# A change to a kernel

A Trainium2 kernel in raw Bass. Each change is traced through the code before it is run; then its result is given, and at the end why.

## The inputs

From the reference program:

~~~python
kernel_name = 'mk_xattn_ffn_d1_seqx_r2_7a18c0'
~~~

The reference program's inputs, by name, type and shape:

~~~text
x: float32 [16, 512, 512]
ctx_1024: float32 [16, 77, 512]
mask_Bx1xSxS2_ik0: int32 [16, 1, 512, 77]
L0_xattn_w_q: float32 [512, 512]
L0_xattn_b_q: float32 [512]
L0_xattn_w_k: float32 [512, 512]
L0_xattn_b_k: float32 [512]
L0_xattn_w_v: float32 [512, 512]
L0_xattn_b_v: float32 [512]
L0_xattn_w_out: float32 [512, 512]
L0_xattn_b_out: float32 [512]
L0_ffn_ln_gamma: float32 [512]
L0_ffn_ln_beta: float32 [512]
L0_ffn_fc1_q: int32 [512, 2048]
L0_ffn_fc1_scales: float32 [4, 2048]
L0_ffn_fc1_bias: float32 [2048]
L0_ffn_fc2_q: int32 [2048, 512]
L0_ffn_fc2_scales: float32 [16, 512]
L0_ffn_fc2_bias: float32 [512]
~~~

## The kernel

This version passes the check below. Parts that the changes do not touch are left out, as marked.

~~~python
from contextlib import ExitStack
import concourse.bass as bass
from concourse import mybir
F32 = mybir.dt.float32
F32R = mybir.dt.float32r
I32 = mybir.dt.int32
ALU = mybir.AluOpType
ACT = mybir.ActivationFunctionType
AX = mybir.AxisListType
P = 128
HI, LO = 0, 1
PASSES = ((HI, HI), (HI, LO), (LO, HI))
BATCH, SEQ, DM = 16, 512, 512
KEYS = 77
HEADS, DK = 16, 32
FF = 2048
EPS = 1e-5
ZERO_POINT = 128.0
SCALE = float(DK) ** -0.5
MASKED = -1.0e30
TT = SEQ // P
KT = DM // P
HG = P // DK
GK = HG * KEYS
NF = FF // P
CUTS = (0, 103, 206, GK)
CTX = BATCH * KEYS
# ... lines 28 to 34 stand in the diff
        for j in range(HG):
            a, b = max(CUTS[t], j * KEYS), min(CUTS[t + 1], (j + 1) * KEYS)
            if a < b:
                out.append((t, a - CUTS[t], a - j * KEYS, b - a, j))
    return out
def wait(eng, sem, value):
    if isinstance(value, int) and value <= 0:
        return
    eng.wait_ge(sem, value)
def by_parity(b, par):
    return b - par if par else b
def one(ap, b):
    return ap[b:b + 1] if isinstance(b, int) else ap[bass.ds(b, 1)]
def keys_and_values(nc, outer, ctxT, wT, b_k, b_v, k_dram, v_dram, w_q, w_o, k_diag, v_diag):
# ... lines 49 to 51 left out
    with ExitStack() as ctx:
        def sb(name, shape, dt=F32):
            return ctx.enter_context(nc.sbuf_tensor(name, shape, dt))
        def sem(name):
            return ctx.enter_context(nc.semaphore(name))
        raw = [sb(f"w_raw{i}", [P, KT, DM]) for i in range(2)]
        ctx_raw = [sb(f"ctx_raw{i}", [P, KT, CHUNK]) for i in range(2)]
        w_k = sb("w_k", [P, 2, KT, DM], F32R)
        w_v = sb("w_v", [P, 2, KT, DM], F32R)
        ctx_s = sb("ctx_split", [P, 2, KT, CTX], F32R)
        bk = sb("bk_col", [P, KT])
        bv = sb("bv_row", [P, DM])
        k_out = [sb(f"k_out{i}", [P, 2, CHUNK], F32R) for i in range(2)]
        v32 = [sb(f"v32_{i}", [P, DM]) for i in range(2)]
        v_out = [sb(f"v_out{i}", [P, 2, DM], F32R) for i in range(2)]
        bank = [ctx.enter_context(nc.psum_tensor(f"kv_bank{i}", [P, 512], F32)) for i in range(4)]
        split_to = [w_k, w_v, w_q, w_o]
        factor = [1.0, 1.0, SCALE, 1.0]
        w_in = [sem(f"w_in{i}") for i in range(4)]
        c_in = [sem(f"ctx_in{i}") for i in range(NC)]
        bias_in = sem("kv_bias_in")
        w_hi, w_lo = sem("kv_w_hi"), sem("kv_w_lo")
        c_hi, c_lo = sem("ctx_hi"), sem("ctx_lo")
        full = sem("kv_full")
        k_hi, k_lo = sem("k_hi"), sem("k_lo")
        v_sum, v_hi, v_lo = sem("v_sum"), sem("v_hi"), sem("v_lo")
        k_kept = [sem(f"k_kept{i}") for i in range(2)]
        v_kept = [sem(f"v_kept{i}") for i in range(2)]
        block = ctx.enter_context(nc.Block())
        NK = NC * KT
        @block.sync
        def _(sp):
            def load_w(i):
                sp.dma_start(raw[i % 2][:, :, :], wT[i].rearrange("(k p) n -> p k n", p=P)).then_inc(w_in[i], 16)
# ... lines 86 to 92 left out
            sp.dma_start(bv[:, :], b_v.partition_broadcast(P)).then_inc(bias_in, 16)
# ... lines 94 to 122 left out
        def _(act):
            def hi_w(i):
                act.wait_ge(w_in[i], 16)
                nc.scalar.activation(split_to[i][:, HI, :, :], raw[i % 2][:, :, :], ACT.Copy,
                                     scale=factor[i]).then_inc(w_hi, 1)
            def hi_ctx(c):
                act.wait_ge(c_in[c], 16)
                nc.scalar.activation(ctx_s[:, HI, :, c * CHUNK:(c + 1) * CHUNK], ctx_raw[c % 2][:, :, :],
                                     ACT.Copy).then_inc(c_hi, 1)
# ... lines 132 to 138 left out
            for n in range(NK):
# ... lines 140 to 143 left out
                nc.scalar.activation(k_out[n % 2][:, HI, :], bank[n % 4][:, 0:CHUNK], ACT.Identity,
                                     bias=bk[:, g:g + 1]).then_inc(k_hi, 1)
                if n in (4, 8):
                    hi_w(1 + n // 4)
            for r, (row, rows) in enumerate(ROWS):
# ... lines 149 to 151 left out
                nc.scalar.activation(v_out[r % 2][0:rows, HI, :], v32[r % 2][0:rows, :], ACT.Copy).then_inc(v_hi, 1)
        @block.vector
        def _(dve):
            def lo_w(i):
                dve.wait_ge(w_hi, i + 1)
                nc.vector.scalar_tensor_tensor(
                    out=split_to[i][:, LO, :, :], in0=raw[i % 2][:, :, :], scalar=factor[i],
                    in1=split_to[i][:, HI, :, :].bitcast(F32), op0=ALU.mult, op1=ALU.subtract).then_inc(w_lo, 1)
            def lo_ctx(c):
                dve.wait_ge(c_hi, c + 1)
                cols = slice(c * CHUNK, (c + 1) * CHUNK)
                nc.vector.tensor_tensor(ctx_s[:, LO, :, cols], ctx_raw[c % 2][:, :, :],
                                        ctx_s[:, HI, :, cols].bitcast(F32), ALU.subtract).then_inc(c_lo, 1)
# ... lines 165 to 170 left out
            for n in range(NK):
                g = n % KT
                dve.wait_ge(k_hi, n + 1)
                nc.vector.scalar_tensor_tensor(
                    out=k_out[n % 2][:, LO, :], in0=bank[n % 4][:, 0:CHUNK], scalar=bk[:, g:g + 1],
                    in1=k_out[n % 2][:, HI, :].bitcast(F32), op0=ALU.add, op1=ALU.subtract).then_inc(k_lo, 1)
                if n in (4, 8):
                    lo_w(1 + n // 4)
            def lo_v(r):
                rows = ROWS[r][1]
                dve.wait_ge(v_hi, r + 1)
                nc.vector.tensor_tensor(v_out[r % 2][0:rows, LO, :], v32[r % 2][0:rows, :],
                                        v_out[r % 2][0:rows, HI, :].bitcast(F32), ALU.subtract).then_inc(v_lo, 1)
            for r, (row, rows) in enumerate(ROWS):
                dve.wait_ge(full, NK + r + 1)
                wait(dve, v_lo, r - 1)
                nc.vector.tensor_tensor(v32[r % 2][0:rows, :], bank[(NK + r) % 4][0:rows, :], bv[0:rows, :],
                                        ALU.add).then_inc(v_sum, 1)
# ... lines 189 to 192 left out
        def _(pe):
            for n in range(NK):
# ... lines 195 to 201 left out
                for i, (s, m) in enumerate(PASSES):
                    for k in range(KT):
                        mm = nc.tensor.matmul(bank[n % 4][:, 0:CHUNK], w_k[:, s, k, g * P:(g + 1) * P],
                                              ctx_s[:, m, k, c * CHUNK:(c + 1) * CHUNK],
                                              start=(i == 0 and k == 0), stop=(i == 2 and k == KT - 1))
                mm.then_inc(full, 1)
            pe.wait_ge(w_lo, 2)
            for r, (row, rows) in enumerate(ROWS):
# ... lines 210 to 213 left out
                for i, (s, m) in enumerate(PASSES):
                    for k in range(KT):
                        mm = nc.tensor.matmul(bank[(NK + r) % 4][0:rows, :], ctx_s[:, s, k, row:row + rows],
# ... lines 217 to 241 left out
def attention(nc, x, mask, b_q, b_o, ident_dram, k_dram, v_dram, x2_dram, w_q, w_o, k_diag, v_diag):
    with ExitStack() as ctx:
        def sb(name, shape, dt=F32):
            return ctx.enter_context(nc.sbuf_tensor(name, shape, dt))
        def sem(name):
            return ctx.enter_context(nc.semaphore(name))
        ident = sb("ident", [P, P])
# ... lines 249 to 270 left out
        bias = sb("bias", [P, 2, TT, KEYS])
        score = ctx.enter_context(nc.psum_tensor("score", [P, TT, 512], F32))
        work = [ctx.enter_context(nc.psum_tensor(f"work{i}", [P, 512], F32)) for i in range(2)]
        tbank = [ctx.enter_context(nc.psum_tensor(f"tbank{i}", [P, 512], F32)) for i in range(2)]
        const_in = sem("const_in")
# ... lines 276 to 279 left out
        half_set, ln_own, var_done, rstd_done, ln_done, xn_done = (
            sem(n) for n in ("half_set", "ln_own", "var_done", "rstd_done", "ln_done", "xn_done"))
# ... lines 282 to 284 left out
        x_hi, q_hi, a_hi = sem("x_hi"), sem("q_hi"), sem("a_hi")
# ... lines 286 to 288 left out
        def run(eng, start, body, end):
            start()
            body(0, 0)
            body(1, 1)
            with eng.Fori(1, BATCH // 2 - 1) as pair:
                body(pair * 2, 0)
                body(pair * 2 + 1, 1)
            body(BATCH - 2, 0)
            body(LAST, 1)
            end()
        def exists(b):
            return not isinstance(b, int) or 0 <= b < BATCH
# ... lines 301 to 365 left out
            def end():
                store_x2(LAST - 1, 3)
                for t in range(TT):
                    load_res(LAST, t)
                for t in range(TT):
                    store_x2(LAST, t)
                for t in range(TT):
                    sp.wait_ge(x2_out[t], 16 * BATCH)
# ... lines 374 to 376 left out
            def finish_ln(b):
                if exists(b):
                    pool.wait_ge(var_done, b * 2 + 2)
                    wait(pool, xn_done, b * TT)
                    nc.gpsimd.tensor_tensor(rstd[:, :], var_eps[:, :], minus_half[:, :], ALU.pow).then_inc(rstd_done, 1)
                    pool.wait_ge(rstd_done, b + 1)
                    nc.gpsimd.tensor_tensor(shift[:, :], neg_mean[:, :], rstd[:, :], ALU.mult).then_inc(ln_done, 1)
# ... lines 384 to 410 left out
            def end():
                for t in range(TT):
                    add_bo(LAST, t)
# ... lines 414 to 455 left out
            def a_his(b, par, g):
                if exists(b):
                    act.wait_ge(work_full, ordinal(f"V{g}", b) + 1)
                    if g == 0 and exists(b - 2):
                        act.wait_ge(work_full, ordinal("O3", b - 2) + 1)
                    nc.scalar.activation(aT[:, par, HI, g, :], work[bank_of(f"V{g}", b)][:, :],
                                         ACT.Copy).then_inc(a_hi, 1)
# ... lines 463 to 498 left out
            def end():
                a_his(LAST, 1, 3)
            run(act, start, body, end)
        @block.vector
        def _(dve):
            def token_stats(b, tiles):
                if exists(b):
                    if tiles[0] == 0:
                        dve.wait_ge(x_in, b * 16 + 16)
                        wait(dve, ln_done, b)
                    for t in tiles:
                        nc.vector.bn_stats(stats[:, t, :], x_sb[:, t, :]).then_inc(ln_own, 1)
# ... lines 511 to 540 left out
            def a_los(b, par, g):
                if exists(b):
                    dve.wait_ge(a_hi, b * KT + (g + 1))
                    nc.vector.tensor_tensor(aT[:, par, LO, g, :], work[bank_of(f"V{g}", b)][:, :],
                                            aT[:, par, HI, g, :].bitcast(F32), ALU.subtract).then_inc(work_free, 1)
# ... lines 546 to 602 left out
            def body(b, par):
# ... lines 604 to 637 left out
            def end():
                project(LAST - 1, 3)
                a_los(LAST, 1, 3)
                for t in range(TT):
                    project(LAST, t)
            run(dve, start, body, end)
        @block.tensor
        def _(pe):
            def free_bank(what, b):
                wait(pe, work_free, ordinal(what, b) - 1)
                return work[bank_of(what, b)]
            def free_tile_bank(what, b):
                wait(pe, t_lo, ordinal(what, b) - 1)
                return tbank[bank_of(what, b)]
            def transpose_x(b, k):
                if exists(b):
                    if k == 0:
                        pe.wait_ge(xn_done, b * TT + TT)
                    to = free_tile_bank(f"A{k}", b)
                    for t in range(TT):
                        mm = nc.tensor.transpose(to[:, t * P:(t + 1) * P], x_sb[:, t, k * P:(k + 1) * P],
                                                 ident[:, :])
                    mm.then_inc(t_full, 1)
            def queries(b, g):
                if exists(b):
                    to = free_bank(f"Q{g}", b)
                    if g == 0:
                        pe.wait_ge(t_lo, ordinal("A3", b) + 1)
                    for i, (s, m) in enumerate(PASSES):
                        for k in range(KT):
                            mm = nc.tensor.matmul(to[:, :], w_q[:, s, k, g * P:(g + 1) * P], xT[:, m, k, :],
                                                  start=(i == 0 and k == 0), stop=(i == 2 and k == KT - 1))
                    mm.then_inc(work_full, 1)
            def scores(b, par, g):
                if exists(b):
                    pe.wait_ge(work_free, ordinal(f"Q{g}", b) + 1)
                    if g == 0:
                        pe.wait_ge(k_in[par], by_parity(b, par) * (8 * HG) + 16 * HG)
                    wait(pe, masked, b * KT + g)
                    for t in range(TT):
                        for i, (s, m) in enumerate(PASSES):
                            mm = nc.tensor.matmul(score[:, t, 0:GK], qT[:, g % 2, s, t * P:(t + 1) * P],
                                                  k_diag[:, par, m * KT + g, :], start=(i == 0), stop=(i == 2))
                    mm.then_inc(score_full, 1)
            def transpose_p(b, g, t):
                if t == 0:
                    pe.wait_ge(normed, b * KT + (g + 1))
                to = free_tile_bank(f"T{g}{t}", b)
                for tt in range(TT):
                    mm = nc.tensor.transpose(to[0:CUTS[t + 1] - CUTS[t], tt * P:(tt + 1) * P],
                                             prob[:, g, tt, CUTS[t]:CUTS[t + 1]], ident[:, :])
                mm.then_inc(t_full, 1)
            def weigh_values(b, par, g):
                if exists(b):
                    to = free_bank(f"V{g}", b)
                    pe.wait_ge(t_lo, ordinal(f"T{g}2", b) + 1)
                    if g == 0:
                        pe.wait_ge(v_in[par], (by_parity(b, par) + 2) * (8 * len(value_pieces())))
                    for t in range(3):
                        n = CUTS[t + 1] - CUTS[t]
                        for i, (s, m) in enumerate(PASSES):
                            mm = nc.tensor.matmul(to[:, :], v_diag[0:n, par, t, s * KT + g, :],
                                                  pT[0:n, g % 2, m, t, :],
                                                  start=(t == 0 and i == 0), stop=(t == 2 and i == 2))
                    mm.then_inc(work_full, 1)
            def project(b, par, t):
                if exists(b):
                    to = free_bank(f"O{t}", b)
                    if t == 0:
                        pe.wait_ge(work_free, ordinal("V3", b) + 1)
                    for i, (s, m) in enumerate(PASSES):
                        for g in range(KT):
                            mm = nc.tensor.matmul(to[:, :], aT[:, par, s, g, t * P:(t + 1) * P], w_o[:, m, g, :],
                                                  start=(i == 0 and g == 0), stop=(i == 2 and g == KT - 1))
                    mm.then_inc(work_full, 1)
            def start():
                pe.wait_ge(const_in, 48)
# ... lines 715 to 725 left out
            def body(b, par):
# ... lines 727 to 746 left out
                        weigh_values(b, par, g - 1)
            def end():
                project(LAST - 1, 0, 3)
                weigh_values(LAST, 1, 3)
                for t in range(TT):
                    project(LAST, 1, t)
            run(pe, start, body, end)
def feed_forward(nc, x2_dram, out, ident_dram, gamma, beta, q1, s1, b1, q2, s2, b2):
    with ExitStack() as ctx:
        def sb(name, shape, dt=F32):
# ... lines 757 to 779 stand in the diff
        carrier = sb("carrier3", [P, 2])
        h_scale, h_shift = rstds[:, 1, :], sb("h_shift", [P, TT])
        u_scale, u_shift = sb("u_scale", [P, TT]), sb("u_shift", [P, TT])
        y = sb("y", [P, 2, SEQ])
# ... lines 784 to 809 stand in the diff
            body(1, 1)
            with eng.Fori(1, BATCH // 2 - 1) as pair:
                body(pair * 2, 0)
                body(pair * 2 + 1, 1)
            body(BATCH - 2, 0)
            body(LAST, 1)
            end()
        def exists(b):
# ... lines 818 to 829 stand in the diff
                if exists(b):
                    if exists(b - 2):
                        sp.wait_ge(out_kept[par], by_parity(b, par) * (8 * TT))
                    sp.dma_start(x2[:, par, :, :], one(x2_dram, b).rearrange("o (t p) n -> (o p) t n", p=P)
                                 ).then_inc(x2_in[par], 16)
            def store(b, par):
                if exists(b):
                    for t in range(TT):
                        sp.wait_ge(out_ready, b * TT + (t + 1))
# ... lines 839 to 868 stand in the diff
                    store(b - 1, 1 - par)
                    load_x2(b + 1, 1 - par)
            def end():
                store(LAST, 1)
                for i in range(2):
                    sp.wait_ge(out_kept[i], 8 * TT * BATCH)
            run(sp, start, body, end)
        @block.gpsimd
        def _(pool):
            def residual(b, par):
                if exists(b):
                    for t in range(TT):
                        pool.wait_ge(r_done, b * TT + (t + 1))
                        nc.gpsimd.tensor_tensor(x2[:, par, t, :], x2[:, par, t, :], b2_half[:, :],
                                                ALU.add).then_inc(res_done, 1)
            def finish_ln(b):
                if exists(b):
                    pool.wait_ge(var_done, b * 3 + 3)
                    wait(pool, r_done, b * TT)
                    nc.gpsimd.tensor_tensor(rstds[:, :, :], var_eps[:, :, :], minus_half[:, :, :],
                                            ALU.pow).then_inc(rstd_done, 1)
                    pool.wait_ge(rstd_done, b + 1)
                    nc.gpsimd.tensor_tensor(h_shift[:, :], neg_mean[:, :], h_scale, ALU.mult).then_inc(ln_done, 1)
# ... lines 892 to 1001 stand in the diff
                        nc.vector.bn_aggr(mv[:, t, :], stats[:, t, :]).then_inc(own, 1)
                    mean, var = mv[:, :, 0], mv[:, :, 1]
                    dve.wait_ge(own, b * 8 + 8)
                    nc.vector.tensor_scalar(var_eps[:, 0, :], var, EPS, None, ALU.add).then_inc(var_done, 1)
# ... lines 1006 to 1081 stand in the diff
            def transpose_h(b, k):
# ... lines 1083 to 1119 stand in the diff
                    pe.wait_ge(w2_lo, f + 1)
                for t in range(TT):
                    if f == 0 and exists(b - 1):
                        pe.wait_ge(out_ready, b * TT + (t - 3))
                    for i, (s, m) in enumerate(PASSES):
                        mm = nc.tensor.matmul(acc[:, t, :], a[:, f % 2, s, t * P:(t + 1) * P], w2[:, m, f, :],
# ... lines 1126 to 1150 stand in the diff
              out):
    k_dram = nc.dram_tensor("k_kept_dram", (BATCH, P, 2, KT, KEYS), F32R, kind="Internal").ap()
    v_dram = nc.dram_tensor("v_kept_dram", (CTX, 2 * DM), F32R, kind="Internal").ap()
    x2_dram = nc.dram_tensor("x2_kept_dram", (BATCH, SEQ, DM), F32, kind="Internal").ap()
    with ExitStack() as ctx:
        w_q = ctx.enter_context(nc.sbuf_tensor("w_q", [P, 2, KT, DM], F32R))
        w_o = ctx.enter_context(nc.sbuf_tensor("w_o", [P, 2, KT, DM], F32R))
        k_diag = ctx.enter_context(nc.sbuf_tensor("k_diag", [P, 2, 2 * KT, GK], F32R))
        v_diag = ctx.enter_context(nc.sbuf_tensor("v_diag", [P, 2, 3, 2 * KT, P], F32R))
        keys_and_values(nc, ctx, ctxT, (wkT, wvT, wqT, woT), b_k, b_v, k_dram, v_dram, w_q, w_o, k_diag, v_diag)
        attention(nc, x, mask, b_q, b_o, ident, k_dram, v_dram, x2_dram, w_q, w_o, k_diag, v_diag)
    feed_forward(nc, x2_dram, out, ident, gamma, beta, q1, s1, b1, q2, s2, b2)
def kernel(x, ctx_1024, mask_Bx1xSxS2_ik0, L0_xattn_w_q, L0_xattn_b_q, L0_xattn_w_k, L0_xattn_b_k, L0_xattn_w_v,
           L0_xattn_b_v, L0_xattn_w_out, L0_xattn_b_out, L0_ffn_ln_gamma, L0_ffn_ln_beta, L0_ffn_fc1_q,
           L0_ffn_fc1_scales, L0_ffn_fc1_bias, L0_ffn_fc2_q, L0_ffn_fc2_scales, L0_ffn_fc2_bias):
    import numpy as np
    import concourse.bacc as bacc
    from concourse.bass_utils import run_bass_kernel_spmd
    def column(v):
        return np.asarray(v).reshape(-1, P).T
    arrays = {
        "x": x,
        "ctxT": np.asarray(ctx_1024).reshape(CTX, DM).T,
        "mask": np.asarray(mask_Bx1xSxS2_ik0).reshape(BATCH, SEQ, KEYS),
        "wqT": np.asarray(L0_xattn_w_q).T,
        "b_q": column(L0_xattn_b_q),
        "wkT": np.asarray(L0_xattn_w_k).T,
        "b_k": column(L0_xattn_b_k),
        "wvT": np.asarray(L0_xattn_w_v).T,
        "b_v": L0_xattn_b_v,
        "woT": np.asarray(L0_xattn_w_out).T,
        "b_o": L0_xattn_b_out,
        "identity": np.eye(P, dtype=np.float32),
# ... lines 1184 to 1190 stand in the diff
        "fc2_bias": L0_ffn_fc2_bias,
    }
    nc = bacc.Bacc("TRN2", target_bir_lowering=False, num_devices=1)
    given, args = {}, []
    for name, a in arrays.items():
        a = np.ascontiguousarray(a)
        given[f"in_{name}"] = a
        args.append(nc.dram_tensor(f"in_{name}", a.shape, mybir.dt.from_np(a.dtype), kind="ExternalInput").ap())
    out = nc.dram_tensor("out_x", (BATCH, SEQ, DM), F32, kind="ExternalOutput").ap()
    xattn_ffn(nc, *args, out)
    return run_bass_kernel_spmd(nc, [given], core_ids=[0]).results[0]["out_x"]
~~~

## The check

Each version is built for the chip and then run in the instruction-level simulator with its race detector on. The run must end, and the outputs must be finite and agree with the reference within bounds. A version can fail by a data race, a semaphore race, a deadlock, NaN or inf, wrong values, a read of memory that it has not written, or a refusal by the build. The simulator fills memory that was never written with NaN and refuses most reads of bytes that still belong to an earlier tile.

## Change 1, to the kernel above

~~~diff
--- before.py
+++ after.py
@@ -28,7 +28,6 @@
 CHUNK_B = 4
 CHUNK = CHUNK_B * KEYS
 LAST = BATCH - 1
-STAGED = 3
 def value_pieces():
     out = []
     for t in range(3):
@@ -757,23 +756,22 @@
             return ctx.enter_context(nc.sbuf_tensor(name, shape, dt))
         def sem(name):
             return ctx.enter_context(nc.semaphore(name))
-        hT = [sb("hT0", [P, 2, KT, SEQ], F32R)]
-        stage_at = nc.sbuf_base
-        hT.append(sb("hT1", [P, 2, KT, SEQ], F32R))
-        h = sb("h", [P, TT, DM])
-        def staged(name, n, dt):
-            return [nc.alloc_sbuf_tensor_at(f"{name}{i}", [P, 512], dt, offset=stage_at + 2048 * (4 * i + n))
-                    for i in range(STAGED)]
-        q1_sb, q2_sb = staged("q1_sb", 0, I32), staged("q2_sb", 1, I32)
-        w1_f, w2_f = staged("w1_f", 2, F32), staged("w2_f", 3, F32)
-        w1 = sb("w1", [P, 2, KT, FF], F32R)
+        ident = sb("ident3", [P, P])
+        w1_at = nc.sbuf_base
+        w1 = sb("w1", [P, KT, FF], F32R)
+        w1_codes = nc.alloc_sbuf_tensor_at("w1_codes", [P, KT, FF], I32, offset=w1_at)
+        w2_at = nc.sbuf_base
         w2 = sb("w2", [P, 2, NF, DM], F32R)
-        ident = sb("ident3", [P, P])
+        w2_codes = nc.alloc_sbuf_tensor_at("w2_codes", [P, 2, NF, DM], I32, offset=w2_at)
+        w2_f = nc.alloc_sbuf_tensor_at("w2_f", [P, 2, NF, DM], F32, offset=w2_at)
+        hT = [sb(f"hT{i}", [P, 2, KT, SEQ], F32R) for i in range(2)]
         gam, bet = sb("gamma_col", [P, KT]), sb("beta_col", [P, KT])
-        b1_in = sb("b1_in", [P, NF])
-        b1_all, b1_half = sb("b1_all", [P, NF]), sb("b1_half", [P, NF])
+        s1_col = sb("s1_col", [P, KT, NF])
+        b1_col = sb("b1_col", [P, NF])
         b2_half = sb("b2_half", [P, DM])
         x2 = sb("x2", [P, 2, TT, DM])
+        h = sb("h", [P, TT, DM])
+        h_f = sb("h_f", [P, 2, SEQ])
         stats, mv = sb("stats3", [P, TT, 6]), sb("mv3", [P, TT, 2])
         var_eps, rstds = sb("var_eps3", [P, 2, TT]), sb("rstds", [P, 2, TT])
         neg_mean, minus_half = sb("neg_mean3", [P, TT]), sb("minus_half3", [P, 2, TT])
@@ -784,26 +782,26 @@
         th = sb("th", [P, 2, SEQ])
         a = sb("a", [P, 2, 2, SEQ], F32R)
         acc = ctx.enter_context(nc.psum_tensor("acc", [P, TT, 512], F32))
-        f_bank = [ctx.enter_context(nc.psum_tensor(f"f_bank{i}", [P, 512], F32)) for i in range(2)]
-        h_bank = [ctx.enter_context(nc.psum_tensor(f"h_bank{i}", [P, 512], F32)) for i in range(2)]
+        g_bank = [ctx.enter_context(nc.psum_tensor(f"g_bank{k}", [P, 512], F32)) for k in range(KT)]
         const_in, b2_done = sem("const_in3"), sem("b2_done")
-        w_in = [sem(f"w_in3_{i}") for i in range(STAGED)]
-        q_f, w_f, w1_hi, w1_lo, w2_hi, w2_lo = (sem(n) for n in ("q_f", "w_f", "w1_hi", "w1_lo", "w2_hi", "w2_lo"))
-        b1_full, b1_sum, b1_done = sem("b1_full"), sem("b1_sum"), sem("b1_done")
+        w1_in, w2_in = sem("w1_in"), sem("w2_in")
+        w1_done, q_f, w_f, w2_hi, w2_lo = (sem(n) for n in ("w1_done", "q_f", "w_f", "w2_hi", "w2_lo"))
         x2_in = [sem(f"x2_in{i}") for i in range(2)]
         out_kept = [sem(f"out_kept{i}") for i in range(2)]
         half_set, own, var_done, rstd_done, ln_done = (
             sem(n) for n in ("half_set3", "ln_own3", "var_done3", "rstd_done3", "ln_done3"))
         h_done, r_done, res_done = sem("h_done"), sem("r_done"), sem("res_done")
-        h_full, h_hi, h_lo = sem("h_full"), sem("h_hi"), sem("h_lo")
-        f_full, th_done, y_done, a_done, a_hi, a_lo = (
-            sem(n) for n in ("f_full", "th_done", "y_done", "a_done", "a_hi3", "a_lo3"))
-        g_done, acc_full, out_ready = sem("g_done"), sem("acc_full"), sem("out_ready")
+        h_full, h_scaled, h_hi, h_lo = sem("h_full"), sem("h_scaled"), sem("h_hi"), sem("h_lo")
+        g_full, y_begun, added, th_done, a_done, a_hi, a_lo = (
+            sem(n) for n in ("g_full", "y_begun", "added", "th_done", "a_done", "a_hi3", "a_lo3"))
+        f2_done, acc_full, out_ready = sem("f2_done"), sem("acc_full"), sem("out_ready")
         block = ctx.enter_context(nc.Block())
         AHEAD = 2
-        IN_H = NF - 2
-        NEXT_LN = 3
-        NEXT_H = (6, 8, 10, 12)
+        ADDS = KT - 1
+        NEXT_STATS = {2: (0, 1), 3: (2, 3)}
+        NEXT_ROWS = {4: (0, 1), 5: (2, 3)}
+        NEXT_RES = {6: (0, 1), 7: (2, 3)}
+        NEXT_H = {8: 0, 9: 1, 11: 2, 13: 3}
         def run(eng, start, body, end):
             start()
             body(0, 0)
@@ -818,12 +816,8 @@
             return not isinstance(b, int) or 0 <= b < BATCH
         def first(b):
             return isinstance(b, int) and b == 0
-        def next_ln(b):
-            return NF - 4 if first(b) else NEXT_LN
-        def next_h(b, f):
-            if first(b):
-                return {NF - 2: (0, 1), NF - 1: (2, 3)}.get(f, ())
-            return (NEXT_H.index(f),) if f in NEXT_H else ()
+        def back(b, f, steps):
+            return (b, f - steps) if f >= steps else (b - 1, f - steps + NF)
         @block.sync
         def _(sp):
             def load_x2(b, par):
@@ -839,30 +833,24 @@
                         sp.dma_start(one(out, b)[:, t * P:(t + 1) * P, :].rearrange("o p n -> (o p) n"),
                                      x2[:, par, t, :]).then_inc(out_kept[par], 16)
             def load_w(f):
-                i = f % STAGED
-                if f >= STAGED:
-                    sp.wait_ge(w1_lo, f - STAGED + 1)
-                    sp.wait_ge(w2_lo, f - STAGED + 1)
-                    sp.wait_ge(b1_full, f - STAGED + 1)
-                elif f == STAGED - 1:
-                    sp.wait_ge(h_full, KT)
+                if f >= 2 * AHEAD:
+                    sp.wait_ge(w2_lo, f - 2 * AHEAD + 1)
                 cols = slice(f * P, (f + 1) * P)
-                sp.dma_start(q1_sb[i][:, :].rearrange("p (k n) -> p k n", n=P),
-                             q1.rearrange("(k p) n -> p k n", p=P)[:, :, cols]).then_inc(w_in[i], 16)
-                sp.dma_start(w1_f[i][:, :].rearrange("p (k n) -> p k n", n=P),
-                             s1[:, cols].partition_broadcast(P)).then_inc(w_in[i], 16)
-                sp.dma_start(q2_sb[i][:, :], q2[cols, :]).then_inc(w_in[i], 16)
-                sp.dma_start(w2_f[i][:, :], s2[f, :].partition_broadcast(P)).then_inc(w_in[i], 16)
+                sp.dma_start(w1_codes[:, :, cols], q1.rearrange("(k p) n -> p k n", p=P)[:, :, cols]
+                             ).then_inc(w1_in, 16)
+                sp.dma_start(w2_codes[:, LO, f, :], q2[cols, :]).then_inc(w2_in, 16)
+                sp.dma_start(w2_f[:, HI, f, :], s2[f, :].partition_broadcast(P)).then_inc(w2_in, 16)
             def start():
                 load_x2(0, 0)
                 load_w(0)
-                for to, of in ((ident, ident_dram), (gam, gamma), (bet, beta), (b1_in, b1)):
+                for to, of in ((ident, ident_dram), (gam, gamma), (bet, beta), (b1_col, b1)):
                     sp.dma_start(to[:, :], of).then_inc(const_in, 16)
+                sp.dma_start(s1_col[:, :, :], s1).then_inc(const_in, 16)
                 load_w(1)
                 sp.dma_start(b2_half[:, :], b2.partition_broadcast(P)).then_inc(const_in, 16)
                 load_w(2)
                 load_x2(1, 1)
-                for f in range(STAGED, NF):
+                for f in range(3, NF):
                     load_w(f)
             def body(b, par):
                 if not first(b):
@@ -892,110 +880,123 @@
                     nc.gpsimd.tensor_tensor(u_shift[:, :], neg_mean[:, :], rstds[:, 0, :], ALU.mult).then_inc(ln_done, 1)
                     nc.gpsimd.tensor_scalar(u_scale[:, :], rstds[:, 0, :], 1.0, None, ALU.add).then_inc(ln_done, 1)
             def dequantise(f):
-                i = f % STAGED
-                pool.wait_ge(w_in[i], 64 * (f // STAGED + 1))
-                for q in (q1_sb[i], q2_sb[i]):
-                    nc.gpsimd.tensor_scalar(q[:, :].bitcast(F32), q[:, :], -ZERO_POINT, None,
-                                            ALU.add).then_inc(q_f, 1)
-                for n, (q, w) in enumerate(((q1_sb[i], w1_f[i]), (q2_sb[i], w2_f[i]))):
-                    pool.wait_ge(q_f, 2 * f + n + 1)
-                    nc.gpsimd.tensor_tensor(w[:, :], q[:, :].bitcast(F32), w[:, :], ALU.mult).then_inc(w_f, 1)
+                cols = slice(f * P, (f + 1) * P)
+                pool.wait_ge(w1_in, 16 * (f + 1))
+                nc.gpsimd.tensor_scalar(w1[:, :, cols], w1_codes[:, :, cols], -ZERO_POINT, None,
+                                        ALU.add).then_inc(w1_done, 1)
+                pool.wait_ge(w2_in, 32 * (f + 1))
+                w = w2_f[:, LO, f, :]
+                nc.gpsimd.tensor_scalar(w, w2_codes[:, LO, f, :], -ZERO_POINT, None, ALU.add).then_inc(q_f, 1)
+                pool.wait_ge(q_f, f + 1)
+                nc.gpsimd.tensor_tensor(w, w, w2_f[:, HI, f, :], ALU.mult).then_inc(w_f, 1)
+            def h_los(b, par):
+                if exists(b):
+                    for k in range(KT):
+                        pool.wait_ge(h_hi, b * KT + (k + 1))
+                        nc.gpsimd.tensor_tensor(hT[par][:, LO, k, :], h_f[:, k % 2, :],
+                                                hT[par][:, HI, k, :].bitcast(F32), ALU.subtract).then_inc(h_lo, 1)
             def start():
                 nc.gpsimd.memset(minus_half[:, :, :], -0.5).then_inc(half_set, 1)
                 pool.wait_ge(half_set, 1)
                 finish_ln(0)
                 dequantise(0)
+                h_los(0, 0)
                 dequantise(1)
                 pool.wait_ge(b2_done, 1)
-                residual(0, 0)
             def body(b, par):
                 if first(b):
-                    for f in range(AHEAD, NF):
+                    for f in range(AHEAD, 2 * AHEAD):
                         dequantise(f)
-                finish_ln(b + 1)
+                    residual(0, 0)
+                    for f in range(2 * AHEAD, NF):
+                        dequantise(f)
+                        if f == 8:
+                            finish_ln(1)
+                else:
+                    finish_ln(b + 1)
                 residual(b + 1, 1 - par)
+                h_los(b + 1, 1 - par)
             run(pool, start, body, lambda: None)
         @block.scalar
         def _(act):
-            def make_h(b, par):
-                if exists(b):
-                    act.wait_ge(ln_done, b * 3 + 3)
-                    if exists(b - 1):
-                        act.wait_ge(h_full, b * KT)
-                    if isinstance(b, int) and b == 1:
-                        act.wait_ge(w1_lo, IN_H + 1)
-                        act.wait_ge(w2_lo, IN_H + 1)
-                        act.wait_ge(b1_full, IN_H + 1)
-                    for t in range(TT):
+            def make_h(b, par, tiles):
+                if exists(b):
+                    if tiles[0] == 0:
+                        act.wait_ge(ln_done, b * 3 + 3)
+                        if exists(b - 1):
+                            act.wait_ge(h_full, b * KT)
+                    for t in tiles:
                         nc.scalar.activation(h[:, t, :], x2[:, par, t, :], ACT.Identity,
                                              scale=rstds[:, 1, t:t + 1], bias=h_shift[:, t:t + 1]).then_inc(h_done, 1)
-            def make_r(b, par):
-                if exists(b):
-                    for t in range(TT):
+            def make_r(b, par, tiles):
+                if exists(b):
+                    for t in tiles:
                         act.wait_ge(h_done, b * TT + (t + 1))
                         nc.scalar.activation(x2[:, par, t, :], x2[:, par, t, :], ACT.Identity,
                                              scale=u_scale[:, t:t + 1], bias=u_shift[:, t:t + 1]).then_inc(r_done, 1)
             def h_his(b, par, k):
                 if exists(b):
                     act.wait_ge(h_full, b * KT + (k + 1))
-                    if isinstance(b, int) and b == 1:
-                        act.wait_ge(w1_lo, NF)
-                        act.wait_ge(w2_lo, NF)
-                        act.wait_ge(b1_full, NF)
-                    if exists(b - 2):
-                        act.wait_ge(f_full, (b - 1) * NF)
-                    nc.scalar.activation(hT[par][:, HI, k, :], h_bank[k % 2][:, :], ACT.Copy).then_inc(h_hi, 1)
+                    wait(act, h_lo, b * KT + (k - 1))
+                    nc.scalar.activation(h_f[:, k % 2, :], g_bank[k][:, :], ACT.Identity,
+                                         scale=gam[:, k:k + 1], bias=bet[:, k:k + 1]).then_inc(h_scaled, 1)
+                    act.wait_ge(h_scaled, b * KT + (k + 1))
+                    if k == 0 and exists(b - 2):
+                        act.wait_ge(g_full, (b - 1) * (NF * KT))
+                    nc.scalar.activation(hT[par][:, HI, k, :], h_f[:, k % 2, :], ACT.Copy).then_inc(h_hi, 1)
             def split_w(f):
-                act.wait_ge(w_f, 2 * f + 2)
-                for k in range(KT):
-                    nc.scalar.activation(w1[:, HI, k, f * P:(f + 1) * P], w1_f[f % STAGED][:, k * P:(k + 1) * P],
-                                         ACT.Copy, scale=gam[:, k:k + 1]).then_inc(w1_hi, 1)
-                nc.scalar.activation(w2[:, HI, f, :], w2_f[f % STAGED][:, :], ACT.Copy, scale=0.25).then_inc(w2_hi, 1)
-            def silu(b, f):
-                i = f % 2
+                act.wait_ge(w_f, f + 1)
+                nc.scalar.activation(w2[:, HI, f, :], w2_f[:, LO, f, :], ACT.Copy,
+                                     scale=0.25).then_inc(w2_hi, 1)
+            def begin(b, f):
                 n = b * NF + f
-                act.wait_ge(f_full, n + 1)
-                if first(b):
-                    act.wait_ge(b1_done, f + 1)
+                act.wait_ge(g_full, n * KT + 1)
                 wait(act, a_lo, n - 1)
-                nc.scalar.activation(th[:, i, :], f_bank[i][:, :], ACT.Tanh, scale=0.5,
-                                     bias=b1_half[:, f:f + 1]).then_inc(th_done, 1)
-                nc.scalar.activation(y[:, i, :], f_bank[i][:, :], ACT.Identity,
-                                     bias=b1_all[:, f:f + 1]).then_inc(y_done, 1)
+                nc.scalar.activation(y[:, f % 2, :], g_bank[0][:, :], ACT.Identity, scale=s1_col[:, 0, f:f + 1],
+                                     bias=b1_col[:, f:f + 1]).then_inc(y_begun, 1)
+            def tanh(b, f):
+                n = b * NF + f
+                act.wait_ge(added, (n + 1) * ADDS)
+                nc.scalar.activation(th[:, f % 2, :], y[:, f % 2, :], ACT.Tanh, scale=0.5).then_inc(th_done, 1)
             def a_his(b, f):
-                n = b * NF + f
-                act.wait_ge(a_done, n + 1)
-                wait(act, g_done, n - 1)
-                nc.scalar.activation(a[:, f % 2, HI, :], y[:, f % 2, :], ACT.Copy).then_inc(a_hi, 1)
+                if exists(b):
+                    n = b * NF + f
+                    act.wait_ge(a_done, n + 1)
+                    wait(act, f2_done, n - 1)
+                    nc.scalar.activation(a[:, f % 2, HI, :], y[:, f % 2, :], ACT.Copy).then_inc(a_hi, 1)
             def start():
-                act.wait_ge(const_in, 80)
-                make_h(0, 0)
+                act.wait_ge(const_in, 96)
+                make_h(0, 0, range(TT))
                 split_w(0)
                 for k in range(KT):
                     h_his(0, 0, k)
                 split_w(1)
-                make_r(0, 0)
+                make_r(0, 0, range(TT))
             def body(b, par):
                 for f in range(NF):
+                    begin(b, f)
+                    a_his(*back(b, f, 1))
                     if first(b) and f + AHEAD < NF:
                         split_w(f + AHEAD)
-                    silu(b, f)
-                    a_his(b, f)
-                    if f == next_ln(b) + 1:
-                        make_h(b + 1, 1 - par)
-                    if f == next_ln(b) + 2:
-                        make_r(b + 1, 1 - par)
-                    for k in next_h(b, f):
-                        h_his(b + 1, 1 - par, k)
-            run(act, start, body, lambda: None)
+                    if f - 1 in NEXT_H:
+                        h_his(b + 1, 1 - par, NEXT_H[f - 1])
+                    make_h(b + 1, 1 - par, NEXT_ROWS[f]) if f in NEXT_ROWS else None
+                    make_r(b + 1, 1 - par, NEXT_RES[f]) if f in NEXT_RES else None
+                    tanh(b, f)
+            def end():
+                a_his(LAST, NF - 1)
+            run(act, start, body, end)
         @block.vector
         def _(dve):
-            def layernorms(b, par):
-                if exists(b):
-                    dve.wait_ge(x2_in[par], by_parity(b, par) * 8 + 16)
-                    wait(dve, ln_done, b * 3)
-                    for t in range(TT):
+            def token_stats(b, par, tiles):
+                if exists(b):
+                    if tiles[0] == 0:
+                        dve.wait_ge(x2_in[par], by_parity(b, par) * 8 + 16)
+                        wait(dve, ln_done, b * 3)
+                    for t in tiles:
                         nc.vector.bn_stats(stats[:, t, :], x2[:, par, t, :]).then_inc(own, 1)
+            def layernorms(b):
+                if exists(b):
                     dve.wait_ge(own, b * 8 + 4)
                     nc.vector.tensor_copy(carrier[:, 1:2], carrier[:, 0:1])
                     for t in range(TT):
@@ -1006,76 +1007,69 @@
                     nc.vector.tensor_scalar(var_eps[:, 1, :], var, 1.0 + EPS, EPS * EPS,
                                             ALU.mult, ALU.add).then_inc(var_done, 1)
                     nc.vector.tensor_scalar(neg_mean[:, :], mean, -1.0, None, ALU.mult).then_inc(var_done, 1)
-            def h_los(b, par, k):
-                if exists(b):
-                    dve.wait_ge(h_hi, b * KT + (k + 1))
-                    nc.vector.tensor_tensor(hT[par][:, LO, k, :], h_bank[k % 2][:, :],
-                                            hT[par][:, HI, k, :].bitcast(F32), ALU.subtract).then_inc(h_lo, 1)
             def split_w(f):
-                i = f % STAGED
-                dve.wait_ge(w1_hi, KT * (f + 1))
-                for k in range(KT):
-                    ins = nc.vector.scalar_tensor_tensor(
-                        out=w1[:, LO, k, f * P:(f + 1) * P], in0=w1_f[i][:, k * P:(k + 1) * P],
-                        scalar=gam[:, k:k + 1], in1=w1[:, HI, k, f * P:(f + 1) * P].bitcast(F32),
-                        op0=ALU.mult, op1=ALU.subtract)
-                ins.then_inc(w1_lo, 1)
                 dve.wait_ge(w2_hi, f + 1)
-                nc.vector.scalar_tensor_tensor(out=w2[:, LO, f, :], in0=w2_f[i][:, :], scalar=0.25,
+                nc.vector.scalar_tensor_tensor(out=w2[:, LO, f, :], in0=w2_f[:, LO, f, :], scalar=0.25,
                                                in1=w2[:, HI, f, :].bitcast(F32),
                                                op0=ALU.mult, op1=ALU.subtract).then_inc(w2_lo, 1)
-            def finish_bias(f):
-                dve.wait_ge(b1_full, f + 1)
-                nc.vector.tensor_tensor(b1_all[:, f:f + 1], h_bank[f % 2][:, f:f + 1], b1_in[:, f:f + 1],
-                                        ALU.add).then_inc(b1_sum, 1)
-                dve.wait_ge(b1_sum, f + 1)
-                nc.vector.tensor_scalar(b1_half[:, f:f + 1], b1_all[:, f:f + 1], 0.5, None,
-                                        ALU.mult).then_inc(b1_done, 1)
+            def add_group(b, f, k):
+                n = b * NF + f
+                dve.wait_ge(g_full, n * KT + (k + 1))
+                if k == 1:
+                    dve.wait_ge(y_begun, n + 1)
+                else:
+                    dve.wait_ge(added, n * ADDS + (k - 1))
+                nc.vector.scalar_tensor_tensor(out=y[:, f % 2, :], in0=g_bank[k][:, :], scalar=s1_col[:, k, f:f + 1],
+                                               in1=y[:, f % 2, :], op0=ALU.mult, op1=ALU.add).then_inc(added, 1)
             def activate(b, f):
-                i, n = f % 2, b * NF + f
-                dve.wait_ge(th_done, n + 1)
-                dve.wait_ge(y_done, n + 1)
-                nc.vector.scalar_tensor_tensor(out=y[:, i, :], in0=th[:, i, :], scalar=1.0, in1=y[:, i, :],
-                                               op0=ALU.add, op1=ALU.mult).then_inc(a_done, 1)
-                dve.wait_ge(a_hi, n + 1)
-                nc.vector.tensor_tensor(a[:, i, LO, :], y[:, i, :], a[:, i, HI, :].bitcast(F32),
-                                        ALU.subtract).then_inc(a_lo, 1)
-            def outputs(b, par):
-                if exists(b):
-                    for t in range(TT):
+                if exists(b):
+                    dve.wait_ge(th_done, b * NF + (f + 1))
+                    nc.vector.scalar_tensor_tensor(out=y[:, f % 2, :], in0=th[:, f % 2, :], scalar=1.0,
+                                                   in1=y[:, f % 2, :], op0=ALU.add, op1=ALU.mult).then_inc(a_done, 1)
+            def a_los(b, f):
+                if exists(b):
+                    dve.wait_ge(a_hi, b * NF + (f + 1))
+                    nc.vector.tensor_tensor(a[:, f % 2, LO, :], y[:, f % 2, :], a[:, f % 2, HI, :].bitcast(F32),
+                                            ALU.subtract).then_inc(a_lo, 1)
+            def outputs(b, par, tiles):
+                if exists(b):
+                    for t in tiles:
                         if t < TT - 1:
                             dve.wait_ge(acc_full, b * (TT - 1) + (t + 1))
                         else:
-                            dve.wait_ge(g_done, b * NF + NF)
+                            dve.wait_ge(f2_done, b * NF + NF)
                         dve.wait_ge(res_done, b * TT + (t + 1))
                         nc.vector.tensor_tensor(x2[:, par, t, :], acc[:, t, :], x2[:, par, t, :],
                                                 ALU.add).then_inc(out_ready, 1)
             def start():
                 nc.vector.memset(carrier[:, 0:1], 0.0)
-                dve.wait_ge(const_in, 80)
-                layernorms(0, 0)
+                dve.wait_ge(const_in, 96)
+                token_stats(0, 0, range(TT))
+                layernorms(0)
                 nc.vector.tensor_scalar(b2_half[:, :], b2_half[:, :], 0.5, None, ALU.mult).then_inc(b2_done, 1)
                 split_w(0)
-                for k in range(KT):
-                    h_los(0, 0, k)
-                finish_bias(0)
                 split_w(1)
-                finish_bias(1)
             def body(b, par):
                 for f in range(NF):
+                    activate(*back(b, f, 1))
+                    if f == 2:
+                        outputs(b - 1, 1 - par, (0, 1))
+                    add_group(b, f, 1)
+                    a_los(*back(b, f, 1))
+                    if f == 2:
+                        outputs(b - 1, 1 - par, (2, 3))
+                    add_group(b, f, 2)
                     if first(b) and f + AHEAD < NF:
                         split_w(f + AHEAD)
-                    if f == 1:
-                        outputs(b - 1, 1 - par)
-                    activate(b, f)
-                    if f == next_ln(b):
-                        layernorms(b + 1, 1 - par)
-                    for k in next_h(b, f):
-                        h_los(b + 1, 1 - par, k)
-                    if first(b) and f + AHEAD < NF:
-                        finish_bias(f + AHEAD)
+                    add_group(b, f, 3)
+                    if f in NEXT_STATS:
+                        token_stats(b + 1, 1 - par, NEXT_STATS[f])
+                    if f == max(NEXT_STATS):
+                        layernorms(b + 1)
             def end():
-                outputs(LAST, 1)
+                activate(LAST, NF - 1)
+                a_los(LAST, NF - 1)
+                outputs(LAST, 1, range(TT))
             run(dve, start, body, end)
         @block.tensor
         def _(pe):
@@ -1083,37 +1077,31 @@
                 if exists(b):
                     if k == 0:
                         pe.wait_ge(h_done, b * TT + TT)
-                        if isinstance(b, int) and b == 1:
-                            pe.wait_ge(b1_done, NF)
-                    wait(pe, h_lo, b * KT + (k - 1))
                     for t in range(TT):
-                        mm = nc.tensor.transpose(h_bank[k % 2][:, t * P:(t + 1) * P], h[:, t, k * P:(k + 1) * P],
+                        mm = nc.tensor.transpose(g_bank[k][:, t * P:(t + 1) * P], h[:, t, k * P:(k + 1) * P],
                                                  ident[:, :])
                     mm.then_inc(h_full, 1)
-            def beta_bias(f):
-                pe.wait_ge(w_f, 2 * f + 1)
-                if f < 2:
-                    pe.wait_ge(h_lo, KT - 1 + f)
+            def group_used(b, f, k):
+                if k == 0:
+                    wait(pe, y_begun, b * NF + (f + 1))
                 else:
-                    pe.wait_ge(b1_sum, f - 1)
-                for k in range(KT):
-                    mm = nc.tensor.matmul(h_bank[f % 2][:, f:f + 1], w1_f[f % STAGED][:, k * P:(k + 1) * P],
-                                          bet[:, k:k + 1], start=(k == 0), stop=(k == KT - 1))
-                mm.then_inc(b1_full, 1)
+                    wait(pe, added, (b * NF + f) * ADDS + k)
             def fc1(b, par, f):
-                n = b * NF + f
                 if f == 0:
                     pe.wait_ge(h_lo, b * KT + KT)
                 if first(b):
-                    pe.wait_ge(w1_lo, f + 1)
-                wait(pe, y_done, n - 1)
-                for i, (s, m) in enumerate(PASSES):
-                    for k in range(KT):
-                        mm = nc.tensor.matmul(f_bank[f % 2][:, :], w1[:, s, k, f * P:(f + 1) * P],
-                                              hT[par][:, m, k, :],
-                                              start=(i == 0 and k == 0), stop=(i == 2 and k == KT - 1))
-                mm.then_inc(f_full, 1)
+                    pe.wait_ge(w1_done, f + 1)
+                for k in range(KT):
+                    group_used(*back(b, f, 1), k)
+                    if f and NEXT_H.get(f - 1) == k and exists(b + 1):
+                        pe.wait_ge(h_scaled, (b + 1) * KT + (k + 1))
+                    for part in (HI, LO):
+                        mm = nc.tensor.matmul(g_bank[k][:, :], w1[:, k, f * P:(f + 1) * P], hT[par][:, part, k, :],
+                                              start=(part == HI), stop=(part == LO))
+                    mm.then_inc(g_full, 1)
             def fc2(b, f):
+                if not exists(b):
+                    return
                 n = b * NF + f
                 pe.wait_ge(a_lo, n + 1)
                 if first(b):
@@ -1126,25 +1114,20 @@
                                               start=(f == 0 and i == 0), stop=(f == NF - 1 and i == 2))
                     if f == NF - 1 and t < TT - 1:
                         mm.then_inc(acc_full, 1)
-                mm.then_inc(g_done, 1)
+                mm.then_inc(f2_done, 1)
             def start():
-                pe.wait_ge(const_in, 80)
+                pe.wait_ge(const_in, 96)
                 for k in range(KT):
                     transpose_h(0, k)
-                beta_bias(0)
-                beta_bias(1)
             def body(b, par):
                 for f in range(NF):
                     fc1(b, par, f)
-                    if f:
-                        fc2(b, f - 1)
-                    elif exists(b - 1):
-                        fc2(b - 1, NF - 1)
-                    if first(b) and f + AHEAD < NF:
-                        beta_bias(f + AHEAD)
-                    for k in next_h(b, f):
-                        transpose_h(b + 1, k)
+                    fc2(*back(b, f, 2))
+                    if f in NEXT_H and exists(b + 1):
+                        group_used(b, f, NEXT_H[f])
+                        transpose_h(b + 1, NEXT_H[f])
             def end():
+                fc2(LAST, NF - 2)
                 fc2(LAST, NF - 1)
             run(pe, start, body, end)
 def xattn_ffn(nc, x, ctxT, mask, wqT, b_q, wkT, b_k, wvT, b_v, woT, b_o, ident, gamma, beta, q1, s1, b1, q2, s2, b2,
@@ -1184,7 +1167,7 @@
         "gamma": column(L0_ffn_ln_gamma),
         "beta": column(L0_ffn_ln_beta),
         "fc1_q": L0_ffn_fc1_q,
-        "fc1_scales": L0_ffn_fc1_scales,
+        "fc1_scales": np.asarray(L0_ffn_fc1_scales).reshape(KT, NF, P).transpose(2, 0, 1),
         "fc1_bias": column(L0_ffn_fc1_bias),
         "fc2_q": L0_ffn_fc2_q,
         "fc2_scales": L0_ffn_fc2_scales,
~~~

### Trace

1. The diff, hunk by hunk:
- `STAGED` goes.
- SBUF: `w1` shrinks to `[P, KT, FF]` with `w1_codes` over it. `w2_codes` and `w2_f` lie over `w2`. `s1_col`, `b1_col` and `h_f` are new.
- PSUM: `g_bank[0..3]` replaces `f_bank` and `h_bank`. Semaphores: the array `w_in[STAGED]` becomes the scalars `w1_in` and `w2_in`; `w1_done`, `h_scaled`, `g_full`, `y_begun`, `added` and `f2_done` are new.
- SP: `load_w` has a new wait and new targets; `const_in` gets six loads.
- Pool: new `dequantise`, and `h_los` moves there.
- ACT: `h_his` applies gamma and beta; `begin`, `tanh` and a delayed `a_his`.
- DVE: `add_group`, split stats, delayed `a_los`, split `outputs`.
- PE: fc1 per group, fc2 two steps late, transposes into `g_bank`.
- Host: `fc1_scales` is laid out as `[P, KT, NF]`.

2. Space. `w1` takes 32768 bytes, `w2` 65536, `hT` 32768, `x2` 16384, `h` 8192, `a` 8192, `h_f`, `y` and `th` 4096 each, `b2_half` 2048, `ident` 512, the rest under 1 KiB. The total is near 179 KiB, under the 208 KiB usable. PSUM is `acc` 4 banks plus `g_bank` 4 banks, which is 8 of 8.

3. Arithmetic. Codes minus 128 are small integers, so `w1` needs no low part, and HI and LO of `hT` give two passes. Row p of tile f is output column f*128+p, and `reshape(KT, NF, P).transpose(2, 0, 1)` puts scale (k, f*128+p) at `s1_col[p, k, f]`. `begin` adds `b1_col` once, and `add_group` adds k = 1, 2, 3. Tanh uses scale 0.5 on the biased `y`, matching the former halved bias. The values agree.

4. Constants. The loads are ident, gam, bet, b1_col, s1_col and b2_half: 6 × 16 = 96. All three waits ask for 96, the sum of every increment, so no partial set can meet them.

5. In-place aliases of `w2`. The codes land in LO and the scales in HI. Pool multiplies into LO, and `w_f` releases ACT, which overwrites HI after its scales are consumed. DVE waits `w2_hi` before overwriting LO. Each f has its own bytes, so no later load reuses them. Closed.

6. Weight load semaphores. Do the Pool waits identify one load? SP issues `.then_inc(w1_in, 16)` for every f on one semaphore. The only gate is `if f >= 2 * AHEAD: sp.wait_ge(w2_lo, f - 2 * AHEAD + 1)`, so f = 0, 1, 2 and 3 go out with no wait on any earlier weight load. Pool does `pool.wait_ge(w1_in, 16 * (f + 1))`.
Early trip, f = 2: Pool wants `16 * (f + 1)` while loads 2 and 3 may both be in flight. The Trainium skill's DMA page says a DMA's 16 is made of increments from engines that finish independently, that completion is not FIFO per issuing engine, and that two DMAs in flight sharing one semaphore let a wait pass early. Ten increments from load 2 and six from load 3 can stand in for load 2's 16 while part of load 2 is missing.
Middle trip, f = 6: load 8 needs `w2_lo` of 5 only, so loads 7 and 8 can be in flight while Pool waits for 112. At f = 15 no later load exists and 256 is the full total.
From f = 2 on the early trips are open.

7. `w2_in` likewise. Each f adds 32 through two DMAs, and Pool wants `32 * (f + 1)`. For f = 2, increments from `q2` of f = 3 can substitute for missing ones of `s2[2]`. Does anything else order load 3 after load 2? Between them SP only issues `load_x2(1, 1)`; nothing waits. The same substitution applies to loads 2 and 3. The removed code used `w_in[i]` per slot, reloaded only after `w1_lo` and `w2_lo` of the earlier user, with a wait for the full 64 of that slot.

8. Startup of batch 0. Pool runs `finish_ln(0)`, `dequantise(0)`, then `h_los(0, 0)`. ACT runs `make_h`, `split_w(0)` (needs `w_f` 1), then `h_his`; k = 2 waits `h_lo` ≥ 1, supplied by Pool after `h_hi` 1. PE transposes need only `h_done` 4. No cycle.

9. Rest of batch 0. Pool's `finish_ln(1)` follows `dequantise(8)`; load 8 needs `w2_lo` 5, given by DVE at f = 2. `var_done` 6 comes at DVE f = 3, and ACT needs `ln_done` 6 at f = 4. Load 15 needs `w2_lo` 12, from DVE f = 9; ACT first needs `h_lo` 5 at f = 12 (k = 2). Progress holds.

10. `g_bank` reuse. `fc1` at f waits the readers at f-1: `y_begun` for k = 0, `added` n*3+k for the rest. The transpose of k = 0 at f = 8 waits `y_begun` for f = 8, and fc1 at f = 9 waits `h_scaled`. For b = 0, f = 0 those values are not positive, but `h_lo` 4 covers the transposes. Closed.

11. `y`, `th` and `a`. `begin` waits `a_lo` ≥ n-1, which frees `y` and `th` of n-2. `a_his` waits `f2_done` ≥ n-1, so fc2(n-2) has read `a`. `h_f[k % 2]` waits `h_lo` ≥ b*4+k-1, its reader two tiles back. `hT[par]` waits `g_full` ≥ (b-1)*64. Those hold.

12. Batch boundary. At f = 1 PE runs fc2(b-1, 15); DVE's `outputs` at f = 2 need it and it is already issued. fc2(b, 0) waits `out_ready` b*4+t-3, given at that f = 2, whose next `add_group` needs fc1(b, 2), issued earlier. At the end both remaining fc2 calls and `a_los(LAST, 15)` appear. No hang.

13. Weighing. Layout, arithmetic, bank reuse and ordering close. The open fault is the shared `w1_in` and `w2_in`, some of whose waits can be met by increments of different loads. It arises at `dequantise(2)` and precedes everything downstream. The bytes behind that wait are exposed too, but the ambiguous wait is the root and is expected to be reported first, as a semaphore race.

Verdict before the run: it fails with a semaphore race (chance of passing: 9 in 100).

### Result

The version failed with a semaphore race.

~~~text
SemaphoreRace: Pool (I-5343) waits for semaphore $165 w1_in >= 48, which can be met by SP (I-5119) (incremented it to 48) and also by SP (I-5127) (incremented it to 80): on hardware the wait may pass after either.
~~~

## Trying a fix

Step 6 found it: Pool's wait for 48 belongs to load 2, and load 4's increment to 80 is unordered with it. Semaphores per slot f % 4 cure `w1_in` and step 7's `w2_in`. Separately, step 10 missed a cycle: `begin` at f = 9 precedes the `h_his` that fc1 awaits.

~~~diff
--- before.py
+++ after.py
@@ -785,5 +785,6 @@
         g_bank = [ctx.enter_context(nc.psum_tensor(f"g_bank{k}", [P, 512], F32)) for k in range(KT)]
         const_in, b2_done = sem("const_in3"), sem("b2_done")
-        w1_in, w2_in = sem("w1_in"), sem("w2_in")
+        w1_in = [sem(f"w1_in{i}") for i in range(4)]
+        w2_in = [sem(f"w2_in{i}") for i in range(4)]
         w1_done, q_f, w_f, w2_hi, w2_lo = (sem(n) for n in ("w1_done", "q_f", "w_f", "w2_hi", "w2_lo"))
         x2_in = [sem(f"x2_in{i}") for i in range(2)]
@@ -838,7 +839,7 @@
                 cols = slice(f * P, (f + 1) * P)
                 sp.dma_start(w1_codes[:, :, cols], q1.rearrange("(k p) n -> p k n", p=P)[:, :, cols]
-                             ).then_inc(w1_in, 16)
-                sp.dma_start(w2_codes[:, LO, f, :], q2[cols, :]).then_inc(w2_in, 16)
-                sp.dma_start(w2_f[:, HI, f, :], s2[f, :].partition_broadcast(P)).then_inc(w2_in, 16)
+                             ).then_inc(w1_in[f % 4], 16)
+                sp.dma_start(w2_codes[:, LO, f, :], q2[cols, :]).then_inc(w2_in[f % 4], 16)
+                sp.dma_start(w2_f[:, HI, f, :], s2[f, :].partition_broadcast(P)).then_inc(w2_in[f % 4], 16)
             def start():
                 load_x2(0, 0)
@@ -882,8 +883,8 @@
             def dequantise(f):
                 cols = slice(f * P, (f + 1) * P)
-                pool.wait_ge(w1_in, 16 * (f + 1))
+                pool.wait_ge(w1_in[f % 4], 16 * (f // 4 + 1))
                 nc.gpsimd.tensor_scalar(w1[:, :, cols], w1_codes[:, :, cols], -ZERO_POINT, None,
                                         ALU.add).then_inc(w1_done, 1)
-                pool.wait_ge(w2_in, 32 * (f + 1))
+                pool.wait_ge(w2_in[f % 4], 32 * (f // 4 + 1))
                 w = w2_f[:, LO, f, :]
                 nc.gpsimd.tensor_scalar(w, w2_codes[:, LO, f, :], -ZERO_POINT, None, ALU.add).then_inc(q_f, 1)
@@ -975,10 +976,10 @@
             def body(b, par):
                 for f in range(NF):
+                    if f - 1 in NEXT_H:
+                        h_his(b + 1, 1 - par, NEXT_H[f - 1])
                     begin(b, f)
                     a_his(*back(b, f, 1))
                     if first(b) and f + AHEAD < NF:
                         split_w(f + AHEAD)
-                    if f - 1 in NEXT_H:
-                        h_his(b + 1, 1 - par, NEXT_H[f - 1])
                     make_h(b + 1, 1 - par, NEXT_ROWS[f]) if f in NEXT_ROWS else None
                     make_r(b + 1, 1 - par, NEXT_RES[f]) if f in NEXT_RES else None
~~~

Load f waits for `w2_lo` of f - 3, which follows both Pool waits for f - 4, so each slot holds one load. The old ACT order would next deadlock: `begin` at f = 9 needs `g_full`, fc1 needs `h_scaled`, and `h_his` stands behind `begin`. Moved first, `h_his` needs only transposes of the previous step and Pool's `h_lo`. Six more semaphores are needed; a further hidden fault is the main risk. Chance of passing: 85 in 100.

The patched version passed the check.

The pass confirms the whole patch in the simulator, not on a chip. Slots cure the count fault without giving up part of the change. No run tested the `h_his` move alone. Only k = 0 needed it; k = 1 to 3 now also precede `begin`. The forecast's "needs only transposes of the previous step and Pool's `h_lo`" is false: for k = 0, later batches also meet `act.wait_ge(g_full, (b - 1) * (NF * KT))`, satisfied in time.

## Why change 1 failed

An increment that a wait did not count is safe if ordered after the wait, or after the increments that the wait counted; here it was neither. The message states the ambiguity; the Trainium skill's DMA page gives the reason, that a DMA's engines finish independently. A chip could thus dequantise codes that have not landed. Before the change, each slot's reload waited until its earlier contents were consumed.

The trace in hindsight. Step 6 decided it; the result settles the doubt on `w1_in`, while `w2_in` was not reported by any run.

Step 2, "near 179 KiB", is false: the listed buffers make 178688 bytes, 174.5 KiB, plus under 1 KiB.

Steps 9, "Progress holds", and 10, "Closed", are false, and so is step 13 where it says that "bank reuse and ordering close". Step 12's "No hang" holds for the waits at the batch boundary alone. At b = 0, f = 9, `fc1` for k = 0 waits for `h_scaled` 5. That comes from `h_his(1, 1, 0)`, which ACT issues after `begin(0, 9)`. `begin` waits for `g_full` 37, which that same `fc1` group gives. This is a deadlock, read from the code and not shown by a run; the patched version lacks it, since `h_his` precedes `begin`.

To carry over. When several DMA loads share one running count, check that each increment that a wait does not count is ordered after that wait, or after the increments that it counts. When a bank takes on a second use, follow its new wait against the issue order of the engine that satisfies it.
